# A change to a kernel

A Trainium2 kernel in raw Bass. Each change is traced through the code before it is run; then its result is given, and at the end why.

## The inputs

From the reference program:

~~~python
kernel_name = 'mk_decoder_preln_d1_seqx_r8_6e700e'
~~~

The reference program's inputs, by name, type and shape:

~~~text
x: float32 [2, 512, 128]
ctx_768: float32 [2, 77, 96]
L0_attn_W_qkv: float32 [384, 128]
L0_attn_W_o: float32 [128, 128]
L0_xattn_Wq: float32 [128, 128]
L0_xattn_bq: float32 [128]
L0_xattn_Wk: float32 [96, 128]
L0_xattn_bk: float32 [128]
L0_xattn_Wv: float32 [96, 128]
L0_xattn_bv: float32 [128]
L0_xattn_W1: float32 [128, 256]
L0_xattn_b1: float32 [256]
L0_xattn_W2: float32 [256, 128]
L0_xattn_b2: float32 [128]
L0_ffn_gate_w: float32 [128, 8]
L0_ffn_w1: float32 [8, 128, 512]
L0_ffn_w2: float32 [8, 512, 128]
~~~

## The kernel

This version passes the check below. Parts that the changes do not touch are left out, as marked.

~~~python
from contextlib import ExitStack
import numpy as np
import concourse.bass as bass
from concourse import mybir
F32 = mybir.dt.float32
BF16 = mybir.dt.bfloat16
F32R = mybir.dt.float32r
ALU = mybir.AluOpType
ACT = mybir.ActivationFunctionType
AX = mybir.AxisListType
P = 128
B, S, C, H = 2, 512, 128, 16
HD = C // H
NT = S // P
M, CT = 77, 96
MP = 80
E, CAP, FF = 8, 2 * S // 8, 512
NC = FF // P
G = 4
NG = H // G
SCALE = float(np.float32(HD ** -0.5))
EPS = 1e-5
PARTS = 3
SLOT_ROWS = PARTS * PARTS * HD
ALIBI = SLOT_ROWS
MAXROW = P - 2
VW = 32
def max_units(kind):
    if kind == "cross":
        return [(t, tuple(range(G)), M) for t in range(NT)]
    return ([(3, (h,), 4 * P) for h in range(G)] + [(2, (h,), 3 * P) for h in range(G)]
            + [(1, (0, 1), 2 * P), (1, (2, 3), 2 * P), (0, (0, 1, 2, 3), P)])
def exp_units(kind):
    if kind == "cross":
        return [(S * h, S, [(h, 0, 0, 0)]) for h in range(G)]
    units = []
    for a in (0, 2):
        for h in (a, a + 1):
            units.append((2 * S * h, S, [(h, 0, 0, 0)]))
            units.append((2 * S * h + S, S, [(h, 1, 0, 1), (h, 3, 3 * P, 3)]))
        units.append((2 * S * G + S * (a // 2), S, [(a, 2, 0, 2), (a + 1, 2, 2 * P, 2)]))
    return units
def schedule():
    order = []
    add = order.append
    def step(n, ahead=(), soon=(), later=()):
        kind = KIND(n)
        exp = [("scores", n, i) for i in range(len(exp_units(kind)))]
        mx = [("max", m, i) for m in ahead for i in range(len(max_units(KIND(m))))]
        n_slots = max(len(exp), len(mx))
        chunks = []
        if n not in FIRST:
            chunks = [("values", n - 1, j) for j in range(NT if KIND(n - 1) == "self" else 1)] + [("values_out", n - 1)]
        soon, later = list(soon), list(later)
        lead = 3 if n_slots > 6 else 1
        for i in range(n_slots):
            if i < len(exp):
                add(exp[i])
            for _ in range(-(-len(mx) // (n_slots - i))):
                add(mx.pop(0))
            if i >= 1:
                for _ in range(-(-len(soon) // (n_slots - i))):
                    add(soon.pop(0))
            if not chunks and not soon and later:
                for _ in range(-(-len(later) // (n_slots - i))):
                    add(later.pop(0))
            if chunks and i >= lead + (chunks[0][0] == "values_out"):
                add(chunks.pop(0))
        order.extend(chunks + soon + later)
        for m in ahead:
            add(("negmax", m))
    def out(*groups):
        return [("output", n) for n in groups]
    for m in (0, 1):
        order.extend(("max", m, i) for i in range(len(max_units("self"))))
        add(("negmax", m))
    step(0, [2])
    step(1, [3])
    step(2, [4], out(0))
    step(3, [5], out(1))
    step(4, [6], out(2))
    step(5, [7], out(3) + [("onT", 0), ("residual", 0), ("xnT", 1, 0), ("q2", 0)])
    step(6, [], out(4, 5)[:1], out(5))
    step(7, [8, 9], out(6)[:0], out(6))
    step(8, [10], [], out(7) + [("onT", 1), ("residual", 1), ("xnT", 1, 1), ("q2", 1)])
    step(9, [11], [], out(8))
    step(10, [], [], out(9))
    step(11, [], [], out(10))
    def mlp(b):
        return [("onT", 2 + b), ("hidden", b, 0), ("hidden", b, 1), ("mlp", b), ("xnT", 2, b), ("gate", b)]
    order.extend([("values", 11, 0), ("values_out", 11), ("output", 11)])
    order.extend(mlp(0))
    for m in (12, 13):
        order.extend(("max", m, i) for i in range(len(max_units("cross"))))
        add(("negmax", m))
    top = [("top", 0, r) for r in range(ROUNDS)]
    step(12, [14], [], top[0:4])
    step(13, [15], top[4:8], out(12))
    step(14, [], top[8:12], out(13))
    step(15, [], top[12:16], out(14))
    order.extend([("values", 15, 0), ("values_out", 15), ("output", 15), ("slots", 0)])
    order.extend(mlp(1))
    order.extend([("choose", 0), ("gather", 0), ("turn", 0), ("choose", 1)])
    for k in range(B * E):
        add(("experts_hidden", k))
        if k + 1 == E:
            add(("slots", 1))
            add(("choose", E))
        if k + 1 < B * E:
            add(("gather", k + 1))
            add(("turn", k + 1))
        add(("experts_out", k))
        if k + 2 < B * E and k + 2 != E:
            add(("choose", k + 2))
        if k < E - 1:
            order.extend(("top", 1, r) for r in range(3 * k, min(3 * k + 3, ROUNDS)))
        add(("combine", k))
        if (k + 1) % E == 0:
            add(("finish", k // E))
    return order
GROUPS = [("self", b, g) for b in range(B) for g in range(NG)] + [("cross", b, g) for b in range(B) for g in range(NG)]
NGR = len(GROUPS)
ROUNDS = CAP // 8
FIRST = (0, 12)
def KIND(n):
    return GROUPS[n][0]
MX_FIRST, ST_FIRST = [0], [0]
for _kind, _, _ in GROUPS:
    MX_FIRST.append(MX_FIRST[-1] + len(max_units(_kind)))
    ST_FIRST.append(ST_FIRST[-1] + len(exp_units(_kind)))
def play(handlers):
    for what, *args in schedule():
        if what in handlers:
            handlers[what](*args)
def decoder_block(nc, x, first, ctxw, late, rows, k_fixed, q_fixed, k2_fixed, mw1, mw2, out):
    MXB, STB = 3, 3
    ctx = ExitStack()
    with ctx:
        def sb(name, shape, dt=F32):
            return ctx.enter_context(nc.sbuf_tensor(name, shape, dt))
        def sem(name):
            return ctx.enter_context(nc.semaphore(name))
        def cut(tile, *widths):
            at, res = 0, []
            for w in widths:
                res.append(tile[:, at:at + w])
                at += w
            return res
        ps = [ctx.enter_context(nc.psum_tensor(f"bank{i}", [P, 512], F32)) for i in range(8)]
        mx_banks = [ps[2], ps[3], ps[6]]
        st_banks = [ps[4], ps[5], ps[7]]
        pv_bank, tp_bank = ps[0], ps[1]
# ... lines 153 to 155 left out
        xnT = sb("xnT", [P, B, S])
# ... lines 157 to 183 left out
        nmT = [sb(f"nmT{i}", [2 * G, S], BF16) for i in range(2)]
# ... lines 185 to 187 left out
        onT = sb("onT", [P, S])
# ... lines 189 to 205 left out
        hidden = [prob[0][:, i * S:(i + 1) * S] for i in range(2)]
        xin = [prob[1][:, i * CAP:(i + 1) * CAP] for i in range(2)]
        q_scr = [nc.dram_tensor(f"q_scr{i}", (PARTS, HD * H, S), BF16, kind="Internal").ap() for i in range(2 * B)]
        k_scr = [nc.dram_tensor(f"k_scr{b}", (PARTS, HD * H, S), BF16, kind="Internal").ap() for b in range(B)]
        k2_scr = nc.dram_tensor("k2_scr", (PARTS, HD * H, B * MP), BF16, kind="Internal").ap()
# ... lines 211 to 244 left out
        s_nmT = sem("s_nmT")
# ... lines 246 to 250 left out
        s_oT = sem("s_oT")
# ... lines 252 to 287 left out
        def _(sp):
            def stack_q(i, b):
                sp.wait_ge(s_qparts, i + 1)
                sp.dma_start(q_scr[i].rearrange("p c s -> c p s"), qparts[i % 2][:]).then_inc(s_qscr, 16)
                sp.wait_ge(s_qscr, 16 * (i + 1))
                rows = PARTS * HD
                if i >= B:
                    sp.wait_ge(s_st, ST_FIRST[NG * (b + 1)])
                for p in range(PARTS):
                    src = q_scr[i][p].rearrange("(d h) s -> d (h s)", d=HD).unsqueeze(0).to_broadcast([PARTS, HD, H * S])
                    sp.dma_start(Qs[b][rows * p:rows * p + rows].rearrange("p h s -> p (h s)"), src)\
                        .then_inc(s_qstack[i], 16)
            def stack_k(i, tile, scr, buf, width):
                sp.wait_ge(s_kparts, i + 1)
                sp.dma_start(scr.rearrange("p c s -> c p s"), buf[:, :, 0:width]).then_inc(s_kscr, 16)
                sp.wait_ge(s_kscr, 16 * (i + 1))
                rows = PARTS * HD
                src = scr.rearrange("p (d h) s -> (p d) (h s)", d=HD)
                for r in range(PARTS):
                    sp.dma_start(tile[rows * r:rows * r + rows].rearrange("p h s -> p (h s)"), src)\
                        .then_inc(s_kstack[i], 16)
            xv = x.rearrange("b (t p) c -> p b t c", p=P)
            sp.dma_start(x_sb[:, 0], xv[:, 0]).then_inc(s_x[0], 16)
            sp.dma_start(first_sb[:], first).then_inc(s_first, 16)
            sp.dma_start(x_sb[:, 1], xv[:, 1]).then_inc(s_x[1], 16)
            sp.dma_start(ctxw_sb[:], ctxw).then_inc(s_ctxw, 16)
            sp.dma_start(Ks[0][SLOT_ROWS:P], k_fixed).then_inc(s_fixed[0], 16)
            sp.dma_start(Qs[0][SLOT_ROWS:P], q_fixed).then_inc(s_fixed[0], 16)
            sp.dma_start(late_sb[:], late).then_inc(s_late, 16)
            sp.dma_start(rows_sb[:], rows.partition_broadcast(P)).then_inc(s_late, 16)
            stack_q(0, 0)
            stack_k(0, Ks[0], k_scr[0], kparts[0], S)
            sp.dma_start(Ks[1][SLOT_ROWS:P], k_fixed).then_inc(s_fixed[1], 16)
            sp.dma_start(Qs[1][SLOT_ROWS:P], q_fixed).then_inc(s_fixed[1], 16)
            stack_q(1, 1)
            stack_k(1, Ks[1], k_scr[1], kparts[1], S)
            sp.dma_start(K2s[SLOT_ROWS:P], k2_fixed).then_inc(s_fixed2, 16)
            stack_k(2, K2s, k2_scr, kparts[0], B * MP)
            def negmax(n):
                kind, b, g = GROUPS[n]
                sp.wait_ge(s_nmT, n + 1)
                sp.dma_start(Qs[b][MAXROW:P, G * g:G * g + G], nmT[n % 2][:]).then_inc(s_nmrow[n % 2], 16)
                if n == 2 * NG:
                    sp.wait_ge(s_st, ST_FIRST[B * NG])
                    sp.dma_start(mw1_sb, mw1).then_inc(s_moew, 16)
                    sp.dma_start(mw2_sb, mw2).then_inc(s_moew, 16)
            def finish(b):
                sp.wait_ge(s_fin, b + 1)
                sp.dma_start(out.rearrange("b (t p) c -> p b t c", p=P)[:, b], x_sb[:, b]).then_inc(s_out, 16)
            play({"negmax": negmax, "q2": lambda b: stack_q(B + b, b), "finish": finish})
            sp.wait_ge(s_out, 16 * B)
        @block.gpsimd
        def _(pool):
            links = 0
            def link(ins):
                nonlocal links
                links += 1
                ins.then_inc(s_pool, 1)
                pool.wait_ge(s_pool, links)
            def rstd_of(n, b):
                pool.wait_ge(s_var, n + 1)
                pool.tensor_tensor(rstd[:, NT * b:NT * b + NT], veps[:, NT * b:NT * b + NT], neghalf[:],
                                   ALU.pow).then_inc(s_rstd, 1)
            def split_keys(i, width):
                pool.wait_ge(s_kfull, i + 1)
                if i >= 2:
                    pool.wait_ge(s_kscr, 16 * (i - 1))
                p, f, r = kparts[i % 2], full[1][:, 0:width], rest[1][:, 0:width]
                link(pool.tensor_copy(p[:, 0, 0:width], f))
                link(pool.tensor_tensor(r, f, p[:, 0, 0:width], ALU.subtract))
                link(pool.tensor_copy(p[:, 1, 0:width], r))
                pool.tensor_tensor(p[:, 2, 0:width], r, p[:, 1, 0:width], ALU.subtract).then_inc(s_kparts, 1)
                pool.wait_ge(s_kparts, i + 1)
            link(pool.memset(neghalf[:], -0.5))
            pool.memset(V2s[:], 0.0).then_inc(s_vpad, 1)
            pool.memset(Vs[0][:], 0.0).then_inc(s_vpad, 1)
            rstd_of(0, 0)
            link(pool.memset(maskb[:], 0.0))
            pool.affine_select(out=maskb[:], in_=maskb[:], compare_op=ALU.is_ge, fill=-1e30, base=0,
                               pattern=[[-1, P]], channel_multiplier=1).then_inc(s_const, 1)
            pool.wait_ge(s_vpad, 2)
            pool.memset(V2s[:, :, :, HD:HD + 1], 1.0).then_inc(s_vpad, 1)
            pool.memset(Vs[0][:, :, :, HD:HD + 1], 1.0).then_inc(s_vpad, 1)
            rstd_of(1, 1)
            split_keys(0, S)
            pool.memset(Vs[1][:], 0.0).then_inc(s_vpad, 1)
            pool.wait_ge(s_vpad, 5)
            pool.memset(Vs[1][:, :, :, HD:HD + 1], 1.0).then_inc(s_vpad, 1)
            split_keys(1, S)
            split_keys(2, B * MP)
            link(pool.memset(ones[:], 1.0))
            def scores(n, i):
                if KIND(n) == "cross":
                    return
                at, width, blocks = exp_units("self")[i]
                pool.wait_ge(s_exp, ST_FIRST[n] + i + 1)
                nb = len(blocks)
                if nb == 1:
                    v = prob[n % 2][:, at:at + P].unsqueeze(1)
                else:
                    step = blocks[1][2]
                    v = prob[n % 2][:, at:at + S].rearrange("p (n s) -> p n s", s=P)[:, 0:step // P + 1:step // P, :]
                pool.affine_select(out=v, in_=v, compare_op=ALU.is_ge, fill=0.0, base=0,
                                   pattern=[[0, nb], [1, P]], channel_multiplier=-1).then_inc(s_causal, 1)
            play({"scores": scores,
                  "residual": lambda b: rstd_of(B + b, b),
                  "mlp": lambda b: rstd_of(2 * B + b, b)})
        @block.scalar
        def _(act):
            def copy_xnT(i, b, bank):
                act.wait_ge(s_xnTp, i + 1)
                act.copy(xnT[:, b], bank[:]).then_inc(s_xnT, 1)
            def copy_values(b):
                act.wait_ge(s_vp, b + 1)
                act.wait_ge(s_vpad, 4 + 2 * b)
                act.copy(Vs[b][:, :, :, 0:HD], v_banks[b][:].rearrange("p (t h d) -> p t h d", t=NT, d=HD))\
                    .then_inc(s_v, 1)
            def copy_keys(i, width):
                act.wait_ge(s_kp, i + 1)
                if i >= 1:
                    act.wait_ge(s_kparts, i)
                if i < B:
                    act.copy(full[1][:, 0:width], k_banks[i][:, 0:width]).then_inc(s_kfull, 1)
                else:
                    act.activation(full[1][:, 0:width], k_banks[i][:, 0:width], ACT.Identity, bias=bk_sb[:, 0:1])\
                        .then_inc(s_kfull, 1)
# ... lines 414 to 421 left out
            act.wait_ge(s_late, 32)
            copy_keys(2, B * MP)
            def negmax_out(n):
                act.wait_ge(s_nmTp, n + 1)
                if n >= 2:
                    act.wait_ge(s_nmrow[n % 2], 16 * (n // 2))
                act.copy(nmT[n % 2][:], pv_bank[:].bitcast(BF16)[0:2 * G, 0:S]).then_inc(s_nmT, 1)
            def scores(n, i):
                rows = P if KIND(n) == "self" else M
                at, width, blocks = exp_units(KIND(n))[i]
                seq = ST_FIRST[n] + i
                act.wait_ge(s_st, seq + 1)
                if n >= 2:
                    act.wait_ge(s_pv, n - 1)
                act.activation(prob[n % 2][0:rows, at:at + width], st_banks[seq % STB][0:rows, 0:width],
                               ACT.Exp).then_inc(s_exp, 1)
            def values_out(n):
                act.wait_ge(s_pv, n + 1)
                if n >= 2:
                    act.wait_ge(s_oTp, n - 1)
                act.copy(oT[n % 2][:], pv_bank[:]).then_inc(s_oT, 1)
            def hidden_mlp(b, j):
                act.wait_ge(s_h1p, 2 * b + j + 1)
                act.activation(h1[b][:, j], tp_bank[:], ACT.Relu, bias=b1_sb[:, j:j + 1]).then_inc(s_h1, 1)
            def gate(b):
                act.wait_ge(s_gz, b + 1)
                act.activation(pr[b][:], pr[b][:], ACT.Exp).then_inc(s_gexp, 1)
            def turn(k):
                act.wait_ge(s_turn, k + 1)
                if k >= 2:
                    act.wait_ge(s_comb, k - 1)
                act.copy(scatter[k % 2][:], turn_bank[:].rearrange("p (t s) -> p t s", t=NT)).then_inc(s_scatter, 1)
            def experts_hidden(k):
                act.wait_ge(s_hid, k + 1)
                if k >= 2:
                    act.wait_ge(s_yp, k - 1)
                act.activation(hidden[k % 2], hid_banks[k % 2][:], ACT.Gelu).then_inc(s_gelu, 1)
            def experts_out(k):
                act.wait_ge(s_yp, k + 1)
                act.wait_ge(s_pslot, k + 1)
                if k >= 2:
                    act.wait_ge(s_comb, k - 1)
                act.activation(ys[k % 2][:, 0], y_bank[:, 0:C], ACT.Copy, scale=pslot[k % 2][:, 0:1])\
                    .then_inc(s_yhi, 1)
            play({"negmax": negmax_out, "scores": scores, "values_out": values_out,
                  "xnT": lambda ln, b: copy_xnT(B * ln + b, b, tp_bank), "hidden": hidden_mlp, "gate": gate,
                  "turn": turn, "experts_hidden": experts_hidden, "experts_out": experts_out})
        @block.vector
        def _(dve):
            links = 0
            def link(ins):
                nonlocal links
                links += 1
                ins.then_inc(s_dve, 1)
                dve.wait_ge(s_dve, links)
            def statistics(b):
                for t in range(NT):
                    ins = dve.bn_stats(stats[:, t], x_sb[:, b, t])
                link(ins)
                for t in range(NT):
                    ins = dve.bn_aggr(mv[:, NT * b + t], stats[:, t])
                link(ins)
                dve.tensor_scalar(veps[:, NT * b:NT * b + NT], mv[:, NT * b:NT * b + NT, 1], EPS, None, ALU.add)\
                    .then_inc(s_var, 1)
            def normalise_tokens(n, b):
                dve.wait_ge(s_rstd, n + 1)
                for t in range(NT):
                    i = NT * b + t
                    ins = dve.tensor_scalar(xn[:, b, t], x_sb[:, b, t], mv[:, i, 0:1], rstd[:, i:i + 1],
                                            ALU.subtract, ALU.mult)
                ins.then_inc(s_xn, 1)
                dve.wait_ge(s_xn, n + 1)
            def split_queries(i, bank, bias):
                dve.wait_ge(s_qp, i + 1)
                p, f, r = qparts[i % 2], full[0][:], rest[0][:]
                if i >= 2:
                    dve.wait_ge(s_qscr, 16 * (i - 1))
                dve.tensor_scalar(f, bank[:], bias, SCALE, ALU.add, ALU.mult).then_inc(s_qfull, 1)
                dve.wait_ge(s_qfull, i + 1)
                link(dve.tensor_copy(p[:, 0], f))
                link(dve.tensor_tensor(r, f, p[:, 0], ALU.subtract))
                link(dve.tensor_copy(p[:, 1], r))
                dve.tensor_tensor(p[:, 2], r, p[:, 1], ALU.subtract).then_inc(s_qparts, 1)
# ... lines 505 to 516 left out
            for b in range(B):
                v = V2s[:, b, :, 0:HD]
                dve.tensor_tensor(v, v, bv_sb.rearrange("p (h d) -> p h d", d=HD), ALU.add).then_inc(s_v2, 1)
            def maxima(n, i):
                t, heads, keys = max_units(KIND(n))[i]
                seq = MX_FIRST[n] + i
                dve.wait_ge(s_mx, seq + 1)
                bank = mx_banks[seq % MXB][:, 0:len(heads) * keys].rearrange("p (h k) -> p h k", k=keys)
                dve.tensor_reduce(nmax[n % 2][:, t, heads[0]:heads[0] + len(heads)], bank, AX.X, ALU.max,
                                  negate=True).then_inc(s_mxfree, 1)
            def negmax(n):
                dve.wait_ge(s_mxfree, MX_FIRST[n + 1])
                if n >= 2:
                    dve.wait_ge(s_nmTp, n - 1)
                link(dve.tensor_copy(nmp[n % 2][:, :, 0, :], nmax[n % 2][:]))
                dve.tensor_tensor(nmp[n % 2][:, :, 1, :], nmax[n % 2][:], nmp[n % 2][:, :, 0, :], ALU.subtract)\
                    .then_inc(s_nmp, 1)
            def output(n):
                kind, b, g = GROUPS[n]
                dve.wait_ge(s_oTp, n + 1)
                tp = tp_bank[:].rearrange("p (t h w) -> p t h w", t=NT, w=VW)
                link(dve.reciprocal(rden[:], tp[:, :, :, HD]))
                w = G * HD
                o = on[b][:, :, w * g:w * g + w].rearrange("p t (h d) -> p t h d", d=HD)
                dve.tensor_tensor(o, tp[:, :, :, 0:HD], rden[:].unsqueeze(3).to_broadcast([P, NT, G, HD]),
                                  ALU.mult).then_inc(s_on, 1)
                dve.wait_ge(s_on, n + 1)
            def copy_onT(i):
                dve.wait_ge(s_onTp, i + 1)
                dve.tensor_copy(onT[:], tp_bank[:]).then_inc(s_onT, 1)
            def add_residual(i, b):
                dve.wait_ge(s_resp, i + 1)
                xb = x_sb[:, b].rearrange("p t c -> p (t c)")
                dve.tensor_tensor(xb, tp_bank[:], xb, ALU.add).then_inc(s_res, 1)
                dve.wait_ge(s_res, i + 1)
                if i >= B:
                    link(dve.tensor_tensor(x_sb[:, b], x_sb[:, b], b2_sb.unsqueeze(1).to_broadcast([P, NT, C]),
                                           ALU.add))
                statistics(b)
                normalise_tokens(B + i, b)
            def split_tokens(ln, b):
                if ln < 2:
                    return
                link(dve.tensor_copy(xns[b][:, 0], xn[:, b]))
                dve.tensor_tensor(xns[b][:, 1], xn[:, b], xns[b][:, 0], ALU.subtract).then_inc(s_xns, 1)
            def gate(b):
                dve.wait_ge(s_gate, b + 1)
                z = tp_bank[:, 0:NT * E].rearrange("p (n e) -> p n e", e=E)
                link(dve.tensor_reduce(gmax[:], z, AX.X, ALU.max))
                dve.tensor_tensor(pr[b][:], z, gmax[:].unsqueeze(2).to_broadcast([P, NT, E]), ALU.subtract)\
                    .then_inc(s_gz, 1)
                dve.wait_ge(s_gexp, b + 1)
                link(dve.tensor_reduce(gsum[:], pr[b][:], AX.X, ALU.add))
                link(dve.reciprocal(gsum[:], gsum[:]))
                dve.tensor_tensor(pr[b][:], pr[b][:], gsum[:].unsqueeze(2).to_broadcast([P, NT, E]), ALU.mult)\
                    .then_inc(s_pr, 1)
                dve.wait_ge(s_pr, b + 1)
                link(dve.tensor_copy(prs[b][:, :, :, 0], pr[b][:]))
                dve.tensor_tensor(prs[b][:, :, :, 1], pr[b][:], prs[b][:, :, :, 0], ALU.subtract).then_inc(s_prs, 1)
                dve.wait_ge(s_prT, b + 1)
                dve.tensor_copy(work[b], tp_bank[0:E, :]).then_inc(s_work, 1)
                dve.wait_ge(s_work, b + 1)
            def top(b, r):
                link(dve.max(top8[:], work[b]))
                link(dve.match_replace(work[b], top8[:], work[b], -1.0))
            def slots(b):
                link(dve.tensor_scalar(sel[b], work[b], 0.0, None, ALU.is_lt))
                link(dve.tensor_tensor_scan(slot[b], sel[b], ones[:], 0.0, ALU.add, ALU.mult))
                dve.tensor_tensor(slot[b], slot[b], sel[b], ALU.mult).then_inc(s_slot, 1)
                dve.wait_ge(s_slotT, b + 1)
                dve.tensor_copy(slT[b][:], tp_bank[:, 0:NT * E].rearrange("p (t n) -> p t n", t=NT)).then_inc(s_slT, 1)
                dve.wait_ge(s_slT, b + 1)
            def choose(k):
                b, e = divmod(k, E)
                if k >= 2:
                    dve.wait_ge(s_turn, k - 1)
                dve.tensor_tensor(onehot[k % 2][:], iota_sb.unsqueeze(1).to_broadcast([P, NT, CAP]),
                                  slT[b][:, :, e:e + 1].to_broadcast([P, NT, CAP]), ALU.is_equal)\
                    .then_inc(s_onehot, 1)
            def gather(k):
                dve.wait_ge(s_gather, k + 1)
                if k >= 2:
                    dve.wait_ge(s_hid, k - 1)
                bank = gather_banks[k % 2]
                dve.tensor_copy(xin[k % 2], bank[:, 0:CAP]).then_inc(s_xin, 1)
                if k >= 2:
                    dve.wait_ge(s_y, k - 1)
                dve.tensor_reduce(pslot[k % 2][:], bank[:, CAP:CAP + 2], AX.X, ALU.add).then_inc(s_pslot, 1)
            def experts_out(k):
                dve.wait_ge(s_yhi, k + 1)
                dve.wait_ge(s_pslot, k + 1)
                dve.scalar_tensor_tensor(ys[k % 2][:, 1], y_bank[:, 0:C], pslot[k % 2][:, 0:1], ys[k % 2][:, 0],
                                         ALU.mult, ALU.subtract).then_inc(s_y, 1)
            def finish(b):
                dve.wait_ge(s_comb, E * (b + 1))
                xb = x_sb[:, b].rearrange("p t c -> p (t c)")
                dve.tensor_tensor(xb, comb_bank[:], xb, ALU.add).then_inc(s_fin, 1)
            play({"max": maxima, "negmax": negmax, "output": output, "onT": copy_onT,
                  "residual": lambda b: add_residual(b, b), "mlp": lambda b: add_residual(B + b, b),
                  "q2": lambda b: split_queries(B + b, tp_bank, bq_sb[:, 0:1]),
                  "xnT": split_tokens, "gate": gate, "top": top, "slots": slots, "choose": choose,
                  "gather": gather, "experts_out": experts_out, "finish": finish})
        @block.tensor
        def _(pe):
            def transposed(bank, tiles):
                for t in range(NT):
                    src = tiles(t)
                    ins = pe.transpose(bank[0:src.shape[1], t * P:t * P + P], src, ident_sb)
                return ins
            pe.wait_ge(s_first, 16)
            for b in range(B):
                pe.wait_ge(s_xn, b + 1)
                transposed(ps[2 + b], lambda t: xn[:, b, t]).then_inc(s_xnTp, 1)
                pe.wait_ge(s_xnT, b + 1)
                pe.matmul(k_banks[b][:], wqkvT_sb[:, C:2 * C], xnT[:, b], start=True, stop=True).then_inc(s_kp, 1)
                pe.matmul(q_banks[b][:], wqkvT_sb[:, 0:C], xnT[:, b], start=True, stop=True).then_inc(s_qp, 1)
                for t in range(NT):
                    ins = pe.matmul(v_banks[b][:, t * C:(t + 1) * C], xnT[:, b, t * P:(t + 1) * P],
# ... lines 635 to 650 left out
            def operands(n):
                kind, b, g = GROUPS[n]
                if kind == "self":
                    return Qs[b][:, G * g:G * g + G], Ks[b][:, G * g:G * g + G]
                return Qs[b][:, G * g:G * g + G], K2s[:, G * g:G * g + G, MP * b:MP * b + M]
            def max_scores(n, i):
                kind, b, g = GROUPS[n]
                q, k = operands(n)
# ... lines 659 to 672 left out
                for j, h in enumerate(heads):
                    ins = pe.matmul(bank[:, j * keys:(j + 1) * keys], q[0:MAXROW, h, t * P:(t + 1) * P],
                                    k[0:MAXROW, h, 0:keys], start=(j == 0), stop=(kind == "cross"),
                                    skip_group_check=True)
                    if kind == "self":
                        ins = pe.matmul(bank[:, (j + 1) * keys - P:(j + 1) * keys], identb[:], maskb[:],
                                        start=False, stop=True, skip_group_check=True)
                ins.then_inc(s_mx, 1)
            def negmax(n):
                if n >= 2:
                    pe.wait_ge(s_oT, pv_issued)
                    pe.wait_ge(s_nmT, n)
                elif n == 1:
                    pe.wait_ge(s_nmT, n)
                pe.wait_ge(s_nmp, n + 1)
                for t in range(NT):
                    ins = pe.transpose(pv_bank[:].bitcast(BF16)[0:2 * G, t * P:(t + 1) * P],
                                       nmp[n % 2][:, t].rearrange("p i h -> p (i h)"), identb[:])
                ins.then_inc(s_nmTp, 1)
            def scores(n, i):
                kind, b, g = GROUPS[n]
                q, k = operands(n)
                at, width, blocks = exp_units(kind)[i]
                seq = ST_FIRST[n] + i
                if i == 0:
                    pe.wait_ge(s_nmrow[n % 2], 16 * (n // 2 + 1))
                if seq >= STB:
                    pe.wait_ge(s_exp, seq - STB + 1)
                for m, (h, j, col, qt) in enumerate(blocks):
                    rows, keys = (P, k[:, h, j * P:(j + 1) * P]) if kind == "self" else (M, k[:, h, :])
                    ins = pe.matmul(st_banks[seq % STB][0:rows, col:col + S - qt * P], keys, q[:, h, qt * P:S],
                                    start=(m == 0), stop=True, skip_group_check=True)
                ins.then_inc(s_st, 1)
            pv_issued = 0
            def values(n, j):
                nonlocal pv_issued
                kind, b, g = GROUPS[n]
                if j == 0:
                    if kind == "self":
                        pe.wait_ge(s_causal, ST_FIRST[n + 1])
                    else:
                        pe.wait_ge(s_exp, ST_FIRST[n + 1])
                        pe.wait_ge(s_v2, B)
                    if n > 0:
                        pe.wait_ge(s_oT, n)
                    pe.wait_ge(s_nmT, nm_issued)
                last = NT - 1 if kind == "self" else 0
                for h, at, qt in sorted((h, at + col, qt) for at, _, bl in exp_units(kind) for h, jj, col, qt in bl
                                        if jj == j):
                    v, rows = (Vs[b][:, j, G * g + h, :], P) if kind == "self" else (V2s[:, b, G * g + h, :], M)
                    ins = pe.matmul(pv_bank[VW * h:VW * h + VW, qt * P:S], v,
                                    prob[n % 2][0:rows, at:at + S - qt * P], start=(j == 0), stop=(j == last),
                                    tile_position=(0, VW * h), skip_group_check=True)
                if j == last:
                    ins.then_inc(s_pv, 1)
                    pv_issued = n + 1
            nm_issued = 0
            def negmax_counted(n):
                nonlocal nm_issued
                negmax(n)
                nm_issued = n + 1
            tp_user = None
            def take_tp(user):
                nonlocal tp_user
                if tp_user:
                    pe.wait_ge(*tp_user)
                tp_user = user
            def output(n):
                pe.wait_ge(s_oT, n + 1)
                take_tp((s_on, n + 1))
                transposed(tp_bank, lambda t: oT[n % 2][:, t * P:(t + 1) * P]).then_inc(s_oTp, 1)
            def turn_on(i):
                pe.wait_ge(s_on, NG * (i + 1))
                take_tp((s_onT, i + 1))
                transposed(tp_bank, lambda t: on[i % B][:, t]).then_inc(s_onTp, 1)
            def residual(b):
                pe.wait_ge(s_late, 32)
                pe.wait_ge(s_onT, b + 1)
                take_tp((s_res, b + 1))
                for t in range(NT):
                    ins = pe.matmul(tp_bank[:, t * C:(t + 1) * C], onT[:, t * P:(t + 1) * P], woT_sb, start=True,
                                    stop=True)
                ins.then_inc(s_resp, 1)
            def turn_xn(ln, b):
                i = B * ln + b
                pe.wait_ge(s_xn, i + 1)
                take_tp((s_xnT, i + 1))
                transposed(tp_bank, lambda t: xn[:, b, t]).then_inc(s_xnTp, 1)
            def q2(b):
                pe.wait_ge(s_xnT, B + b + 1)
                take_tp((s_qfull, B + b + 1))
                pe.matmul(tp_bank[:], wq_sb, xnT[:, b], start=True, stop=True).then_inc(s_qp, 1)
            def hidden_mlp(b, j):
                pe.wait_ge(s_onT, B + b + 1)
                take_tp((s_h1, 2 * b + j + 1))
                pe.matmul(tp_bank[:], w1_sb[:, j * C:(j + 1) * C], onT[:], start=True, stop=True).then_inc(s_h1p, 1)
            def mlp(b):
                pe.wait_ge(s_h1, 2 * b + 2)
                take_tp((s_res, B + b + 1))
                for t in range(NT):
                    for j in range(2):
                        ins = pe.matmul(tp_bank[:, t * C:(t + 1) * C], h1[b][:, j, t * P:(t + 1) * P],
                                        w2_sb[:, j * C:(j + 1) * C], start=(j == 0), stop=(j == 1),
                                        skip_group_check=True)
                ins.then_inc(s_resp, 1)
            def gate(b):
                pe.wait_ge(s_xnT, 2 * B + b + 1)
                take_tp((s_gz, b + 1))
                for t in range(NT):
                    ins = pe.matmul(tp_bank[:, t * E:(t + 1) * E], xnT[:, b, t * P:(t + 1) * P], gw_sb, start=True,
                                    stop=True)
                ins.then_inc(s_gate, 1)
                pe.wait_ge(s_pr, b + 1)
                take_tp((s_work, b + 1))
                transposed(tp_bank, lambda t: pr[b][:, t]).then_inc(s_prT, 1)
            def slots(b):
                pe.wait_ge(s_slot, b + 1)
                take_tp((s_slT, b + 1))
                for t in range(NT):
                    ins = pe.transpose(tp_bank[:, t * E:(t + 1) * E], slot[b][:, t * P:(t + 1) * P],
                                       ident_sb[0:E, 0:E])
                ins.then_inc(s_slotT, 1)
            def gather(k):
                b, e = divmod(k, E)
                pe.wait_ge(s_onehot, k + 1)
# ... lines 798 to 809 left out
                ins.then_inc(s_gather, 1)
            def turn(k):
                if k >= 1:
                    pe.wait_ge(s_scatter, k)
                transposed(turn_bank, lambda t: onehot[k % 2][:, t].bitcast(F32)).then_inc(s_turn, 1)
            def experts_hidden(k):
                b, e = divmod(k, E)
                if k == 0:
# ... lines 818 to 824 left out
                ins.then_inc(s_hid, 1)
            def experts_out(k):
                b, e = divmod(k, E)
                pe.wait_ge(s_gelu, k + 1)
                if k >= 1:
                    pe.wait_ge(s_y, k)
                for c in range(NC):
                    ins = pe.matmul(y_bank[:, 0:C], hidden[k % 2][:, c * CAP:(c + 1) * CAP], mw2_sb[:, e, c],
                                    start=(c == 0), stop=(c == NC - 1))
                ins.then_inc(s_yp, 1)
            def combine(k):
                b, e = divmod(k, E)
                pe.wait_ge(s_y, k + 1)
                pe.wait_ge(s_scatter, k + 1)
                if e == 0 and b:
                    pe.wait_ge(s_fin, b)
                for t in range(NT):
                    for i in range(2):
                        ins = pe.matmul(comb_bank[:, t * C:(t + 1) * C], scatter[k % 2][:, t], ys[k % 2][:, i],
                                        start=(e == 0 and t == 0 and i == 0), stop=(e == E - 1 and i == 1),
                                        skip_group_check=True)
                ins.then_inc(s_comb, 1)
            play({"max": max_scores, "negmax": negmax_counted, "scores": scores, "values": values, "output": output,
                  "onT": turn_on, "residual": residual, "xnT": turn_xn, "q2": q2, "hidden": hidden_mlp, "mlp": mlp,
                  "gate": gate, "slots": slots, "gather": gather, "turn": turn, "experts_hidden": experts_hidden,
                  "experts_out": experts_out, "combine": combine})
def bf16_parts(v):
    out = []
    for _ in range(PARTS):
        hi = (v.view(np.uint32) & np.uint32(0xFFFF0000)).view(np.float32)
        out.append((hi.view(np.uint32) >> 16).astype(np.uint16))
        v = (v - hi).astype(np.float32)
    return np.stack(out)
def fixed_rows(rows, width):
    out = np.zeros((P - SLOT_ROWS, H, width), np.uint16)
    for row, bits in rows:
        out[row - SLOT_ROWS] = bits
    return out
def shape_constants():
    slopes = np.float32([(2.0 ** -0.5) ** (i + 1) for i in range(H)])
    alibi = bf16_parts(np.ascontiguousarray(-(slopes[:, None] * np.arange(S, dtype=np.float32)[None, :])))
    one = np.uint16(0x3F80)
    return {
        "k_fixed": fixed_rows([(ALIBI + i, alibi[i]) for i in range(PARTS)] + [(MAXROW, one), (MAXROW + 1, one)], S),
        "q_fixed": fixed_rows([(ALIBI + i, one) for i in range(PARTS)], S),
        "k2_fixed": fixed_rows([(MAXROW, one), (MAXROW + 1, one)], B * MP),
    }
def kernel(x, ctx_768, L0_attn_W_qkv, L0_attn_W_o, L0_xattn_Wq, L0_xattn_bq, L0_xattn_Wk, L0_xattn_bk,
# ... lines 873 to 877 left out
    def channel_first(w):
        return w.reshape(w.shape[0], H, HD).transpose(0, 2, 1).reshape(w.shape[0], C)
# ... lines 880 to 900 left out
    for name, v in data.items():
        v = np.ascontiguousarray(v)
        arrays[f"in_{name}"] = v
        t = nc.dram_tensor(f"in_{name}", v.shape, mybir.dt.from_np(v.dtype), kind="ExternalInput").ap()
        args[name] = t.bitcast(BF16) if v.dtype == np.uint16 else t
    out = nc.dram_tensor("out", (B, S, C), F32, kind="ExternalOutput").ap()
# ... lines 907 to 910 left out
~~~

## The check

Each version is built for the chip and then run in the instruction-level simulator with its race detector on. The run must end, and the outputs must be finite and agree with the reference within bounds. A version can fail by a data race, a semaphore race, a deadlock, NaN or inf, wrong values, a read of memory that it has not written, or a refusal by the build. The simulator fills memory that was never written with NaN and refuses most reads of bytes that still belong to an earlier tile. The race detector takes semaphore waits and drains, with what follows from them, as order. Queue order serves between TensorE's matmuls and transposes, except in the row-tile case below; on another engine it does not order a compute instruction's write after an earlier compute instruction's read, whatever the distance. It also counts as data races, when nothing orders them, two engines on one PSUM bank and 32-partition quadrant, reads included; two matmuls from different row tiles of one tiling mode into one bank and quadrant; and two Pool instructions in which different Q7 cores both read or both write the same 16 partitions, the cores being counted from each operand's start partition. A wait on an engine's compute instruction covers its earlier compute instructions. Most reads of SBUF or PSUM bytes last written under another tensor's name are refused, padding included.

## Change 1, to the kernel above

~~~diff
--- before.py
+++ after.py
@@ -40,84 +40,80 @@
             units.append((2 * S * h + S, S, [(h, 1, 0, 1), (h, 3, 3 * P, 3)]))
         units.append((2 * S * G + S * (a // 2), S, [(a, 2, 0, 2), (a + 1, 2, 2 * P, 2)]))
     return units
+def together(*streams):
+    clocks, places, merged = [0.0] * len(streams), [0] * len(streams), []
+    while any(p < len(st) for p, st in zip(places, streams)):
+        _, i = min((c, i) for i, c in enumerate(clocks) if places[i] < len(streams[i]))
+        weight, entry = streams[i][places[i]]
+        merged.append((weight, entry))
+        clocks[i] += weight
+        places[i] += 1
+    return merged
 def schedule():
-    order = []
-    add = order.append
-    def step(n, ahead=(), soon=(), later=()):
-        kind = KIND(n)
-        exp = [("scores", n, i) for i in range(len(exp_units(kind)))]
+    def maxima(n):
+        return [(0.6, ("max", n, i)) for i in range(len(max_units(KIND(n))))] + [(1.0, ("negmax", n)), (0, ("negrow", n))]
+    def finish(n):
+        return [(0.9, ("values", n, j)) for j in range(NT if KIND(n) == "self" else 1)] \
+            + [(0.6, ("values_out", n)), (1.2, ("output", n))]
+    def step(n, ahead=()):
+        entries = []
+        add = entries.append
+        exp = [("scores", n, i) for i in range(len(exp_units(KIND(n))))]
         mx = [("max", m, i) for m in ahead for i in range(len(max_units(KIND(m))))]
         n_slots = max(len(exp), len(mx))
-        chunks = []
-        if n not in FIRST:
-            chunks = [("values", n - 1, j) for j in range(NT if KIND(n - 1) == "self" else 1)] + [("values_out", n - 1)]
-        soon, later = list(soon), list(later)
-        lead = 3 if n_slots > 6 else 1
+        chunks = [entry for _, entry in finish(n - 1)] if n not in FIRST else []
         for i in range(n_slots):
             if i < len(exp):
-                add(exp[i])
+                add((W_SLOT, exp[i]))
             for _ in range(-(-len(mx) // (n_slots - i))):
-                add(mx.pop(0))
-            if i >= 1:
-                for _ in range(-(-len(soon) // (n_slots - i))):
-                    add(soon.pop(0))
-            if not chunks and not soon and later:
-                for _ in range(-(-len(later) // (n_slots - i))):
-                    add(later.pop(0))
-            if chunks and i >= lead + (chunks[0][0] == "values_out"):
-                add(chunks.pop(0))
-        order.extend(chunks + soon + later)
+                add((0 if i < len(exp) else W_SLOT, mx.pop(0)))
+            if i == 1 and pending:
+                entries.extend((0, ("negrow", m)) for m in pending)
+                del pending[:]
+            if chunks and i >= (3 if n_slots > 6 else 1):
+                add((0, chunks.pop(0)))
+        entries.extend((W_SLOT / 2, c) for c in chunks)
         for m in ahead:
-            add(("negmax", m))
-    def out(*groups):
-        return [("output", n) for n in groups]
-    for m in (0, 1):
-        order.extend(("max", m, i) for i in range(len(max_units("self"))))
-        add(("negmax", m))
-    step(0, [2])
-    step(1, [3])
-    step(2, [4], out(0))
-    step(3, [5], out(1))
-    step(4, [6], out(2))
-    step(5, [7], out(3) + [("onT", 0), ("residual", 0), ("xnT", 1, 0), ("q2", 0)])
-    step(6, [], out(4, 5)[:1], out(5))
-    step(7, [8, 9], out(6)[:0], out(6))
-    step(8, [10], [], out(7) + [("onT", 1), ("residual", 1), ("xnT", 1, 1), ("q2", 1)])
-    step(9, [11], [], out(8))
-    step(10, [], [], out(9))
-    step(11, [], [], out(10))
+            add((0, ("negmax", m)))
+            pending.append(m)
+        return entries
+    pending = []
+    W_SLOT = 0.85
+    def tail(b):
+        return [(1.6, ("onT", b)), (2.4, ("residual", b)), (2.0, ("norm", b)), (1.8, ("xnT", 1, b)), (4, ("q2", b))]
     def mlp(b):
-        return [("onT", 2 + b), ("hidden", b, 0), ("hidden", b, 1), ("mlp", b), ("xnT", 2, b), ("gate", b)]
-    order.extend([("values", 11, 0), ("values_out", 11), ("output", 11)])
-    order.extend(mlp(0))
-    for m in (12, 13):
-        order.extend(("max", m, i) for i in range(len(max_units("cross"))))
-        add(("negmax", m))
-    top = [("top", 0, r) for r in range(ROUNDS)]
-    step(12, [14], [], top[0:4])
-    step(13, [15], top[4:8], out(12))
-    step(14, [], top[8:12], out(13))
-    step(15, [], top[12:16], out(14))
-    order.extend([("values", 15, 0), ("values_out", 15), ("output", 15), ("slots", 0)])
-    order.extend(mlp(1))
-    order.extend([("choose", 0), ("gather", 0), ("turn", 0), ("choose", 1)])
-    for k in range(B * E):
-        add(("experts_hidden", k))
-        if k + 1 == E:
-            add(("slots", 1))
-            add(("choose", E))
-        if k + 1 < B * E:
-            add(("gather", k + 1))
-            add(("turn", k + 1))
-        add(("experts_out", k))
-        if k + 2 < B * E and k + 2 != E:
-            add(("choose", k + 2))
-        if k < E - 1:
-            order.extend(("top", 1, r) for r in range(3 * k, min(3 * k + 3, ROUNDS)))
-        add(("combine", k))
-        if (k + 1) % E == 0:
-            add(("finish", k // E))
-    return order
+        return [(1.6, ("onT", B + b)), (1.8, ("hidden", b, 0)), (1.8, ("hidden", b, 1)), (3.4, ("mlp", b)),
+                (2.0, ("norm", B + b)), (1.8, ("xnT", 2, b)), (2.2, ("gate", b)), (1.2, ("probs", b)),
+                (1.5, ("choice", b))]
+    def selection(b):
+        return [(1.4, ("top", b, r)) for r in range(ROUNDS)] + [(1.6, ("slots", b)), (1, ("slotsT", b))]
+    def experts(b):
+        first, last = b * E, (b + 1) * E
+        entries = [("choose", first), ("gather", first), ("turn", first), ("choose", first + 1)]
+        for k in range(first, last):
+            entries.append(("experts_hidden", k))
+            if k + 1 < last:
+                entries.append(("gather", k + 1))
+            if k > first:
+                entries.append(("combine", k - 1))
+            entries.append(("experts_out", k))
+            if k + 1 < last:
+                entries.append(("turn", k + 1))
+            if k + 2 < last:
+                entries.append(("choose", k + 2))
+        entries += [("combine", last - 1), ("finish", b)]
+        return [(W_EXPERT / 6, entry) for entry in entries]
+    W_EXPERT = 4.0
+    order = maxima(0) + maxima(1)
+    order += step(0, [2]) + step(1, [3]) + step(2, [4]) + step(3, [5]) + step(4, [6])
+    order += together(step(5, [7]) + step(6) + step(7, [8, 9]), tail(0))
+    order += step(8, [10])
+    order += together(step(9, [11]) + step(10) + step(11) + finish(11), tail(1))
+    order += together(maxima(12) + maxima(13) + step(12, [14]) + step(13, [15]) + step(14) + step(15) + finish(15)
+                      + mlp(1), mlp(0) + selection(0))
+    order += together(experts(0), selection(1))
+    order += experts(1)
+    return [entry for _, entry in order]
 GROUPS = [("self", b, g) for b in range(B) for g in range(NG)] + [("cross", b, g) for b in range(B) for g in range(NG)]
 NGR = len(GROUPS)
 ROUNDS = CAP // 8
@@ -327,14 +323,14 @@
                 kind, b, g = GROUPS[n]
                 sp.wait_ge(s_nmT, n + 1)
                 sp.dma_start(Qs[b][MAXROW:P, G * g:G * g + G], nmT[n % 2][:]).then_inc(s_nmrow[n % 2], 16)
-                if n == 2 * NG:
+                if n == B * NG:
                     sp.wait_ge(s_st, ST_FIRST[B * NG])
                     sp.dma_start(mw1_sb, mw1).then_inc(s_moew, 16)
                     sp.dma_start(mw2_sb, mw2).then_inc(s_moew, 16)
             def finish(b):
                 sp.wait_ge(s_fin, b + 1)
                 sp.dma_start(out.rearrange("b (t p) c -> p b t c", p=P)[:, b], x_sb[:, b]).then_inc(s_out, 16)
-            play({"negmax": negmax, "q2": lambda b: stack_q(B + b, b), "finish": finish})
+            play({"negrow": negmax, "q2": lambda b: stack_q(B + b, b), "finish": finish})
             sp.wait_ge(s_out, 16 * B)
         @block.gpsimd
         def _(pool):
@@ -390,8 +386,7 @@
                 pool.affine_select(out=v, in_=v, compare_op=ALU.is_ge, fill=0.0, base=0,
                                    pattern=[[0, nb], [1, P]], channel_multiplier=-1).then_inc(s_causal, 1)
             play({"scores": scores,
-                  "residual": lambda b: rstd_of(B + b, b),
-                  "mlp": lambda b: rstd_of(2 * B + b, b)})
+                  "norm": lambda i: rstd_of(B + i, i % B)})
         @block.scalar
         def _(act):
             def copy_xnT(i, b, bank):
@@ -425,7 +420,7 @@
                 act.wait_ge(s_nmTp, n + 1)
                 if n >= 2:
                     act.wait_ge(s_nmrow[n % 2], 16 * (n // 2))
-                act.copy(nmT[n % 2][:], pv_bank[:].bitcast(BF16)[0:2 * G, 0:S]).then_inc(s_nmT, 1)
+                act.copy(nmT[n % 2][:], tp_bank[:].bitcast(BF16)[0:2 * G, 0:S]).then_inc(s_nmT, 1)
             def scores(n, i):
                 rows = P if KIND(n) == "self" else M
                 at, width, blocks = exp_units(KIND(n))[i]
@@ -463,7 +458,7 @@
                     act.wait_ge(s_comb, k - 1)
                 act.activation(ys[k % 2][:, 0], y_bank[:, 0:C], ACT.Copy, scale=pslot[k % 2][:, 0:1])\
                     .then_inc(s_yhi, 1)
-            play({"negmax": negmax_out, "scores": scores, "values_out": values_out,
+            play({"negrow": negmax_out, "scores": scores, "values_out": values_out,
                   "xnT": lambda ln, b: copy_xnT(B * ln + b, b, tp_bank), "hidden": hidden_mlp, "gate": gate,
                   "turn": turn, "experts_hidden": experts_hidden, "experts_out": experts_out})
         @block.vector
@@ -553,7 +548,6 @@
                     link(dve.tensor_tensor(x_sb[:, b], x_sb[:, b], b2_sb.unsqueeze(1).to_broadcast([P, NT, C]),
                                            ALU.add))
                 statistics(b)
-                normalise_tokens(B + i, b)
             def split_tokens(ln, b):
                 if ln < 2:
                     return
@@ -565,12 +559,14 @@
                 link(dve.tensor_reduce(gmax[:], z, AX.X, ALU.max))
                 dve.tensor_tensor(pr[b][:], z, gmax[:].unsqueeze(2).to_broadcast([P, NT, E]), ALU.subtract)\
                     .then_inc(s_gz, 1)
+            def probs(b):
                 dve.wait_ge(s_gexp, b + 1)
                 link(dve.tensor_reduce(gsum[:], pr[b][:], AX.X, ALU.add))
                 link(dve.reciprocal(gsum[:], gsum[:]))
                 dve.tensor_tensor(pr[b][:], pr[b][:], gsum[:].unsqueeze(2).to_broadcast([P, NT, E]), ALU.mult)\
                     .then_inc(s_pr, 1)
                 dve.wait_ge(s_pr, b + 1)
+            def choice(b):
                 link(dve.tensor_copy(prs[b][:, :, :, 0], pr[b][:]))
                 dve.tensor_tensor(prs[b][:, :, :, 1], pr[b][:], prs[b][:, :, :, 0], ALU.subtract).then_inc(s_prs, 1)
                 dve.wait_ge(s_prT, b + 1)
@@ -583,6 +579,7 @@
                 link(dve.tensor_scalar(sel[b], work[b], 0.0, None, ALU.is_lt))
                 link(dve.tensor_tensor_scan(slot[b], sel[b], ones[:], 0.0, ALU.add, ALU.mult))
                 dve.tensor_tensor(slot[b], slot[b], sel[b], ALU.mult).then_inc(s_slot, 1)
+            def slotsT(b):
                 dve.wait_ge(s_slotT, b + 1)
                 dve.tensor_copy(slT[b][:], tp_bank[:, 0:NT * E].rearrange("p (t n) -> p t n", t=NT)).then_inc(s_slT, 1)
                 dve.wait_ge(s_slT, b + 1)
@@ -614,7 +611,8 @@
             play({"max": maxima, "negmax": negmax, "output": output, "onT": copy_onT,
                   "residual": lambda b: add_residual(b, b), "mlp": lambda b: add_residual(B + b, b),
                   "q2": lambda b: split_queries(B + b, tp_bank, bq_sb[:, 0:1]),
-                  "xnT": split_tokens, "gate": gate, "top": top, "slots": slots, "choose": choose,
+                  "norm": lambda i: normalise_tokens(B + i, i % B), "xnT": split_tokens, "gate": gate, "probs": probs,
+                  "choice": choice, "top": top, "slots": slots, "slotsT": slotsT, "choose": choose,
                   "gather": gather, "experts_out": experts_out, "finish": finish})
         @block.tensor
         def _(pe):
@@ -679,14 +677,10 @@
                                         start=False, stop=True, skip_group_check=True)
                 ins.then_inc(s_mx, 1)
             def negmax(n):
-                if n >= 2:
-                    pe.wait_ge(s_oT, pv_issued)
-                    pe.wait_ge(s_nmT, n)
-                elif n == 1:
-                    pe.wait_ge(s_nmT, n)
                 pe.wait_ge(s_nmp, n + 1)
-                for t in range(NT):
-                    ins = pe.transpose(pv_bank[:].bitcast(BF16)[0:2 * G, t * P:(t + 1) * P],
+                take_tp((s_nmT, n + 1))
+                for t in range(NT):
+                    ins = pe.transpose(tp_bank[:].bitcast(BF16)[0:2 * G, t * P:(t + 1) * P],
                                        nmp[n % 2][:, t].rearrange("p i h -> p (i h)"), identb[:])
                 ins.then_inc(s_nmTp, 1)
             def scores(n, i):
@@ -703,9 +697,7 @@
                     ins = pe.matmul(st_banks[seq % STB][0:rows, col:col + S - qt * P], keys, q[:, h, qt * P:S],
                                     start=(m == 0), stop=True, skip_group_check=True)
                 ins.then_inc(s_st, 1)
-            pv_issued = 0
             def values(n, j):
-                nonlocal pv_issued
                 kind, b, g = GROUPS[n]
                 if j == 0:
                     if kind == "self":
@@ -715,7 +707,6 @@
                         pe.wait_ge(s_v2, B)
                     if n > 0:
                         pe.wait_ge(s_oT, n)
-                    pe.wait_ge(s_nmT, nm_issued)
                 last = NT - 1 if kind == "self" else 0
                 for h, at, qt in sorted((h, at + col, qt) for at, _, bl in exp_units(kind) for h, jj, col, qt in bl
                                         if jj == j):
@@ -725,12 +716,6 @@
                                     tile_position=(0, VW * h), skip_group_check=True)
                 if j == last:
                     ins.then_inc(s_pv, 1)
-                    pv_issued = n + 1
-            nm_issued = 0
-            def negmax_counted(n):
-                nonlocal nm_issued
-                negmax(n)
-                nm_issued = n + 1
             tp_user = None
             def take_tp(user):
                 nonlocal tp_user
@@ -782,6 +767,7 @@
                     ins = pe.matmul(tp_bank[:, t * E:(t + 1) * E], xnT[:, b, t * P:(t + 1) * P], gw_sb, start=True,
                                     stop=True)
                 ins.then_inc(s_gate, 1)
+            def choice(b):
                 pe.wait_ge(s_pr, b + 1)
                 take_tp((s_work, b + 1))
                 transposed(tp_bank, lambda t: pr[b][:, t]).then_inc(s_prT, 1)
@@ -844,9 +830,9 @@
                                         start=(e == 0 and t == 0 and i == 0), stop=(e == E - 1 and i == 1),
                                         skip_group_check=True)
                 ins.then_inc(s_comb, 1)
-            play({"max": max_scores, "negmax": negmax_counted, "scores": scores, "values": values, "output": output,
+            play({"max": max_scores, "negrow": negmax, "scores": scores, "values": values, "output": output,
                   "onT": turn_on, "residual": residual, "xnT": turn_xn, "q2": q2, "hidden": hidden_mlp, "mlp": mlp,
-                  "gate": gate, "slots": slots, "gather": gather, "turn": turn, "experts_hidden": experts_hidden,
+                  "gate": gate, "choice": choice, "slotsT": slots, "gather": gather, "turn": turn, "experts_hidden": experts_hidden,
                   "experts_out": experts_out, "combine": combine})
 def bf16_parts(v):
     out = []
~~~

### Trace

1. Hunks in order.
- `schedule()` is rebuilt from weighted streams merged by `together`. "negmax" splits into "negmax" (DVE) and "negrow" (PE, ACT, SP), and the new entries are "norm", "probs", "choice" and "slotsT".
- SP: `n == 2 * NG` becomes `n == B * NG`; the handler is keyed "negrow".
- Pool: `rstd_of` is keyed "norm".
- ACT: `negmax_out` reads `tp_bank` instead of `pv_bank` and is keyed "negrow".
- DVE: normalisation leaves `add_residual`; gate splits into three handlers and slots into two.
- PE: `negmax` waits `s_nmp`, calls `take_tp` and writes `tp_bank`. The waits on `s_oT` and `s_nmT` in it go, as does `s_nmT, nm_issued` in `values`. `choice` is split out of gate, and `slots` is keyed "slotsT".

2. Constants: HD = 8, G = 4, NG = 4, B = 2. Groups 0-3 are self batch 0, 4-7 self batch 1, 8-11 cross batch 0 and 12-15 cross batch 1. `B * NG` = 8 = `2 * NG`, so the SP condition keeps its value. Self has 10 exp units and 11 max units; cross has 4 and 4.

3. Does `tp_bank` survive being shared? ACT's read ends with `s_nmT`, and the next user runs `pe.wait_ge(*tp_user)` on `(s_nmT, n + 1)`. Conversely a negrow after an output waits `s_on`, which follows DVE's read. `pv_bank` no longer holds a transpose, so the removed `nm_issued` wait guarded nothing that remains; `values` still waits `s_oT, n`. The first trip has `tp_user = None`, so there `take_tp` adds no wait and the handler itself waits only for `s_nmp >= 1` before PE writes ps[1]. Whether `k_banks`, `q_banks` or `v_banks` use ps[1] is in lines left out; no guess is made.

4. The split DVE handlers. The old `add_residual` ended in normalise, and Pool's rstd waits `s_var`, incremented in `statistics`. Norm follows residual or mlp in both streams, so `s_rstd` n+1 is reachable. norm(i) calls `normalise_tokens(B + i, i % B)`: i = 0..3 gives 2..5, with batches 0,1,0,1. The merged order keeps tail(0), tail(1), mlp(0) in sequence. mlp(0) and mlp(1) sit in different streams: mlp(0) starts at clock 0, while mlp(1) comes after all cross steps, so the counts stay in order. This closes.

5. `probs` waits `s_gexp`, and ACT's gate handler supplies it on the "gate" entry, earlier. `choice` on DVE posts `s_prs` and then waits `s_prT`; PE's choice waits `s_pr`, already posted by probs. `slots` posts `s_slot`, and `slotsT` waits `s_slotT` from PE's handler of the same entry. No cycle appears.

6. First trips of the pending list. `maxima(0)` and `maxima(1)` carry their own negrow. step(0,[2]) ends with ("negmax", 2) and pending = [2]. step(1,[3]) emits scores(1,0), a max, scores(1,1), a max, then negrow(2); pending ends [3]. step(2,[4]) starts with scores(2,0), which waits `s_nmrow[0], 16 * (2 // 2 + 1)` = 32. Increments come from groups 0 and 2, and negrow(2) was placed in step 1. Good: with a lookahead of two, each row lands one step before its use.

7. Middle: step(4,[6]) leaves [6], and step(5,[7]) flushes it at i = 1 and leaves [7]. step(6) flushes [7] at its i = 1. step(7,[8,9]) finds pending empty at i = 1, and at its end adds negmax(8), negmax(9) and pending = [8, 9]. Here the lookahead for group 8 is one step, not two. Is negrow(8) emitted before the first scores of group 8?

8. `step(8, [10])` has KIND cross, exp = 4, mx = 4, n_slots = 4. At i = 0 it adds scores(8,0) and max(10,0). At i = 1 it adds scores(8,1), max(10,1), and only then ("negrow", 8), ("negrow", 9). `order += step(8, [10])` stands alone, and `together` never reorders within a stream, so nothing moves negrow(8) forward.

9. PE at scores(8,0): `if i == 0: pe.wait_ge(s_nmrow[n % 2], 16 * (n // 2 + 1))` is s_nmrow[0] >= 80. The printed SP code increments s_nmrow[0] by 16 for each even group: 0, 2, 4 and 6 give 64. The fifth is negrow(8)'s DMA, behind `sp.wait_ge(s_nmT, 9)`. s_nmT reaches 9 only by ACT's `negmax_out(8)` after `s_nmTp >= 9`, and that increment is PE's own transpose in `negmax(8)`, later in PE's instruction stream. PE cannot pass its own wait to reach it. The reordering that the Trainium skill's tensor engine page grants PE covers only LDWEIGHTS ahead of matmuls, so it gives no escape. The cycle is PE -> SP -> ACT -> PE.

10. Could an earlier stop come first? tail(0) runs beside steps 5 to 7. q2(0) starts at clock 7.8, while step 5 alone spans 11 × 0.85 = 9.35, so it precedes max(8,·) in step 7. SP's q2(0) waits `s_st` for groups 0-3, issued before step 5. onT(0) needs s_on 4, and output(3) is in step 4. Steps 0 to 7 therefore progress.

11. Elsewhere: step 8 leaves [10], flushed in step 9, and step 9 leaves [11], flushed in step 10. maxima(12) and maxima(13) carry negrow inline, and 14 and 15 have two steps of lead. Only group 8 lacks it.

12. Weighing: the ps[1] reuse at negrow(0) is merely possible and rests on unseen lines. The wait at scores(8,0) for 80 against a reachable 64 is certain on every schedule. The forecast is that the run stops with PE waiting on s_nmrow[0], a deadlock.

Verdict before the run: it deadlocks (chance of passing: 3 in 100).

### Result

The version deadlocked.

~~~text
DeadlockException: Deadlock detected!
simulate(): machine quiescent with 14 timeline(s) still parked — deadlock:
  Core 0: ACT waits for PE, PE waits for SP, SP waits for ACT.
  Core 0: ACT is stuck at I-654 (EventSemaphore, just before kernel.py:431): s_st (Sem144) is 80 and must be >= 81. PE I-2791 (Matmult, kernel.py:697) would add 1, but comes 1 instruction after I-2790, where PE is stuck; 31 more instructions would add to it.
  Core 0: PE is stuck at I-2790 (EventSemaphore, just before kernel.py:697): s_nmrow0 (Sem142) is 64 and must be >= 80. SP I-117 (DMACopy, kernel.py:325) would add
~~~

## Trying a fix

Steps 8 and 9 found it: PE's I-2790 is scores(8,0)'s wait, s_nmrow0 64 against 80; SP I-117 is negrow(8)'s row DMA. The message is cut there. A repair must place that pending row before its own group's first scores.

~~~diff
--- before.py
+++ after.py
@@ -63,4 +63,7 @@
         n_slots = max(len(exp), len(mx))
         chunks = [entry for _, entry in finish(n - 1)] if n not in FIRST else []
+        if n in pending:
+            entries.extend((0, ("negrow", m)) for m in pending)
+            del pending[:]
         for i in range(n_slots):
             if i < len(exp):
~~~

Only step 8 finds its own group pending, so negrow(8) and negrow(9) now precede scores(8,0); s_nmrow[0] can reach 80. They also precede max(10,0), so the PE wait on s_nmp orders DVE's rewrite of nmax[0]. The merged MLP and expert streams have not run yet, and their buffer aliases and bank names are left out; a second fault may show there, but the printed waits all look backward. Chance of passing: 79 in 100.

The patched version passed the check.

The run confirms that PE now passes its wait at scores(8,0), which needs the row of group 8 alone, and that no second fault shows in the merged MLP and expert streams; the patched version was not run on a chip. The patch cures the fault. Negrow(8) had to move; negrow(9) moves with it and could have stayed at `i == 1`.

## Why change 1 failed

The deciding rule is in the code: a wait blocks its stream, so the increment that it needs must not lie behind it. Before the change, ("negmax", m) stood at the end of the looking-ahead step, and PE, ACT and SP all acted on it there, before step 8. A chip would hang too: TensorE only pulls LDWEIGHTS ahead, by the Trainium skill's page "TensorE: Matmul & The Clock Gate".

The trace in hindsight. The forecast was right, and steps 8 and 9 decided it. Step 9 follows ACT's dependency through `negmax_out(8)`; the message shows ACT held even earlier, at its own scores(8,0) wait, which closes the same cycle. The clocks in step 10 recount correctly: 7.8 for q2(0) and 11 × 0.85 = 9.35.

Step 3 left the ps[1] reuse at the first negrow open because it rests on lines left out. The patched version keeps that access, so the check does not object to it; this settles nothing about a chip.

To carry over. When a schedule change defers a producer entry into the next step, check every place where the entry can now land in its consumer's own step, as where the lookahead is only one step. In each engine's stream that holds a part of the producer, that part must precede the first wait that depends on it.
